# A change to a kernel

A Trainium2 kernel in raw Bass. Each change is traced through the code before it is run; then its result is given, and at the end why.

## The inputs

From the reference program:

~~~python
kernel_name = 'mk_vit_tower_d1_tok_img2048_r4_07efa1'
~~~

The reference program's inputs, by name, type and shape:

~~~text
x: float32 [16, 192, 64, 2]
L0_tok_log_dt: float32 [192]
L0_tok_B_ri: float32 [192, 64, 2]
L0_tok_inv_A_real: float32 [192, 64]
L0_tok_A_imag: float32 [192, 64]
L0_attn_W_in: float32 [2048, 512]
L0_attn_conv_w: float32 [1024, 1024]
L0_attn_W_x: float32 [160, 1024]
L0_attn_W_dt: float32 [1024, 128]
L0_attn_b_dt: float32 [1024]
L0_attn_D: float32 [1024]
L0_attn_W_out: float32 [512, 1024]
L0_ffn_W_gate: float32 [16, 512]
L0_ffn_W_qkv: float32 [1536, 512]
~~~

## The kernel

This version passes the check below. Parts that the changes do not touch are left out, as marked.

~~~python
import numpy as np
from contextlib import ExitStack
import concourse.bass as bass
from concourse import mybir
from concourse.alu_op_type import AluOpType as ALU
F32 = mybir.dt.float32
F32R = mybir.dt.float32r
BF16 = mybir.dt.bfloat16
F16 = mybir.dt.float16
ACT = mybir.ActivationFunctionType
AX = mybir.AxisListType.X
P = 128
ROWS, STEPS, MODES, LEN = 16, 192, 64, 512
NF = LEN // P
INTER = 1024
NI = INTER // P
HEADS, HD = 16, 32
EPS = 1e-5
NK, NA, NB = NF, 16, 8
NT = NA + NB + NK
SUB = 8
# ... lines 22 to 29 left out
CT = ROWS * CS
PAIRS = ROWS // 2
PT = 2 * STEPS
QB = 64
NQ = STEPS // QB
GATE_COLS, KV_BANK = HEADS, (336, 352, 352)
VC = 3 * HD + 1
# ... lines 37 to 67 left out
def tokens_stage(nc, t, tok, wc_hi, wc_lo, log_dt, a_imag, inv_a_real, b_ri, x_ri, w_x, conv_t, mults, sem):
    def sb(name, shape, dt=F32):
        return t.enter_context(nc.sbuf_tensor(name, shape, dt))
    H = STEPS
# ... lines 72 to 86 left out
    q1 = sb("q1", [P, H, NK])
    q2 = sb("q2", [P, H, NK])
    t1 = sb("t1", [P, 2, SUB, NA, NB])
    t2 = sb("t2", [P, 2, SUB, NA, NB])
# ... lines 91 to 96 left out
    banks = t.enter_context(nc.psum_tensor("wc_ps", [P, NF, 2, 512], F32))
# ... lines 98 to 163 left out
    def _(dve):
        links = [0]
        def link(ins):
            links[0] += 1
            ins.then_inc(chain, 1)
            dve.wait_ge(chain, links[0])
# ... lines 170 to 231 left out
        for kind in range(2):
# ... lines 233 to 267 left out
    def _(act):
# ... lines 269 to 275 left out
        na, nb = slice(0, NA), slice(NA, NA + NB)
# ... lines 277 to 305 left out
    def _(pe):
        def join(slot, first, last):
            for jc in range(NF):
                for ih in range(2):
                    ins = nc.tensor.matmul(banks[:, jc, ih, :], wx_s[:, slot, jc * P:(jc + 1) * P],
# ... lines 311 to 327 left out
        with pe.Fori(0, ROUNDS // 2) as i:
            for b in range(2):
# ... lines 330 to 333 left out
                for h in range(SUB):
                    ins = nc.tensor.matmul(banks[:, 0, b, 64 * h:64 * h + 64],
# ... lines 336 to 340 left out
def mlp_stage(nc, t, tok, wc_hi, wc_lo, w_z, w_out, skip_d, sem):
# ... lines 342 to 354 left out
    sq = sb("sq", [P, NF, CT])
# ... lines 356 to 358 left out
    xn_hi = sb("xn_hi", [P, NF, CT], F32R)
    xn_lo = sb("xn_lo", [P, NF, CT], F32R)
# ... lines 361 to 374 left out
    summed = sem("mlp_summed")
    mean_done = sem("mlp_mean")
    centred = sem("mlp_centred")
    squared = sem("mlp_squared")
    sq_summed = sem("mlp_sq_summed")
    var_done = sem("mlp_var")
    std_ready = sem("mlp_std")
    rstd_ready = sem("mlp_rstd")
    xn_ready = sem("mlp_xn")
    xhi_ready = sem("mlp_xhi")
    xlo_ready = sem("mlp_xlo")
# ... lines 386 to 392 left out
    res_ready = sem("mlp_res")
# ... lines 394 to 406 left out
    def _(sp):
        sp.dma_start(skip[:, :], skip_d).then_inc(skip_in, 16)
        for q, (src, hi, lo) in enumerate(quarters()):
# ... lines 410 to 413 left out
    def _(act):
        for q, (src, hi, lo) in enumerate(quarters()):
# ... lines 416 to 423 left out
        def high(n):
            act.wait_ge(xn_ready, n + 1)
            for a in range(NF):
                nc.scalar.activation(xn_hi[:, a, :], cen[:, a, :], ACT.Copy).then_inc(xhi_ready, 1)
# ... lines 428 to 454 left out
    def _(dve):
        nc.vector.memset(mean_w[:, :], 1.0 / LEN).then_inc(ready, 1)
        nc.vector.memset(eps[:, :], EPS).then_inc(ready, 1)
        for q, (src, hi, lo) in enumerate(quarters()):
# ... lines 459 to 475 left out
        def low(n):
            for a in range(NF):
                dve.wait_ge(xhi_ready, NF * n + a + 1)
                nc.vector.tensor_tensor(xn_lo[:, a, :], cen[:, a, :], xn_hi[:, a, :].bitcast(F32), ALU.subtract).then_inc(xlo_ready, 1)
        def chunk_steps(n, more):
            for i in range(NI):
# ... lines 482 to 488 left out
                nc.vector.tensor_tensor(g_lo[:, i % 2, :], g[:, i % 2, :], g_hi[:, i % 2, :].bitcast(F32), ALU.subtract).then_inc(glo_ready, 1)
# ... lines 490 to 498 left out
            nc.vector.tensor_tensor(chunk(n), rows(y_ps[:, :, :]), chunk(n), ALU.add).then_inc(res_ready, 1)
# ... lines 500 to 509 left out
    def _(pe):
        def mean(n):
            pe.wait_ge(summed, n + 1)
            nc.tensor.matmul(mean_ps[:, :], mean_w[:, :], hsum[:, :], start=True, stop=True).then_inc(mean_done, 1)
        def var(n):
            pe.wait_ge(sq_summed, n + 1)
            nc.tensor.matmul(var_ps[:, :], mean_w[:, :], ssum[:, :], start=True, stop=True).then_inc(var_done, 1)
        def project(n, acc, hi, lo, i, wait):
            for a in range(NF):
                if wait:
                    pe.wait_ge(xhi_ready, NF * n + a + 1)
                    pe.wait_ge(xlo_ready, NF * n + a + 1)
                cols = slice(i * P, (i + 1) * P)
                nc.tensor.matmul(acc, hi[:, a, cols], xn_hi[:, a, :], start=(a == 0), stop=False)
                nc.tensor.matmul(acc, hi[:, a, cols], xn_lo[:, a, :], start=False, stop=False)
                ins = nc.tensor.matmul(acc, lo[:, a, cols], xn_hi[:, a, :], start=False, stop=(a == NF - 1))
            return ins
        def put_out(n, i):
            pe.wait_ge(ghi_ready, NI * n + i + 1)
            pe.wait_ge(glo_ready, NI * n + i + 1)
            for f in range(NF):
# ... lines 531 to 533 left out
                ins = nc.tensor.matmul(y_ps[:, f, :], wo_lo[:, i, cols], g_hi[:, i % 2, :], start=False, stop=(i == NI - 1))
            ins.then_inc(y_done, 1)
        def chunk_steps(n, more):
            for i in range(NI):
                if i:
                    pe.wait_ge(silu_ready, NI * n + i)
                project(n, z_ps[:, :], wz_hi, wz_lo, i, i == 0).then_inc(z_done, 1)
                if i:
                    pe.wait_ge(g_ready, NI * n + i)
                project(n, x_ps[:, :], wc_hi, wc_lo, i, False).then_inc(x_done, 1)
                if i:
                    put_out(n, i - 1)
                if more and i == 0:
                    mean(n + 1)
                if more and i == 3:
                    var(n + 1)
            put_out(n, NI - 1)
        pe.wait_ge(ready, 2)
        mean(0)
        var(0)
        pe.wait_ge(wlo, 4)
# ... lines 555 to 568 stand in the diff
def segments(j):
    return {0: [(False, 0, QB, 0)], 1: [(True, 0, P, 1)], 2: [(True, 0, P, 2), (False, P, QB, 3)]}[j]
def stage_three(nc, tok, w_q, w_kvg, ident_d, mask_d, diag_d, rev_d, out, sem, _):
    t3 = ExitStack()
    with t3:
        attention_stage(nc, t3, tok, w_q, w_kvg, ident_d, mask_d, diag_d, rev_d, out, sem)
class Links:
    def __init__(self, eng, sem, per, n):
        self.eng, self.sem, self.per, self.n, self.k = eng, sem, per, n, 0
    def __call__(self, ins):
        self.k += 1
        ins.then_inc(self.sem, 1)
        self.eng.wait_ge(self.sem, self.n * self.per + self.k)
def attention_stage(nc, t, tok, w_q, w_kvg, ident_d, mask_d, diag_d, rev_d, out, sem):
# ... lines 583 to 588 left out
    G = P // HD
# ... lines 590 to 601 left out
    NBLK = PT // QB
# ... lines 603 to 605 left out
    sq = sb("sq3", [P, NF, PT])
    rstd = hsum
    xn_hi = sb("xn3_hi", [P, NF, PT], F32R)
    xn_lo = sb("xn3_lo", [P, NF, PT], F32R)
    q_hi = sb("q_hi", [P, 2, 2, NBLK, 2, QB], F32R)
    q_lo = sb("q_lo", [P, 2, 2, NBLK, 2, QB], F32R)
    kb_hi = sb("kb_hi", [P, 2, G, PT], F32R)
    kb_lo = sb("kb_lo", [P, 2, G, PT], F32R)
    vb = sb("vb", [P, 2, 4, VC], BF16)
    res = sb("res", [P, 2, TILES, P])
    km = sb("km", [P, HEADS, HD])
    vm = sb("vm", [P, HEADS, HD])
    kex = flat(sq[:, :, :])[:, 0:G * P].rearrange("p (g k) -> p g k", k=P)
    krep = km[:, 4:4 + G, :]
    vsel = sb("vsel", [P, TOK_TILES, HD])
    one = sb("one", [P, 1])
    vblk = sb("vblk", [P, 4, HD])
    top = sb("top", [P, TOK_TILES])
# ... lines 624 to 640 left out
    fill = {name: fill_banks[:, bank, :] for name, bank in FILL_BANK.items()}
# ... lines 642 to 650 left out
    summed = sem("att_summed")
    mean_done = sem("att_mean")
    centred = sem("att_centred")
    squared = sem("att_squared")
    sq_summed = sem("att_sq_summed")
    var_done = sem("att_var")
    std_ready = sem("att_std")
    xn_ready = sem("att_xn")
    xhi_ready = sem("att_xhi")
    norm_step = sem("att_norm_step")
    rstd_ready = sem("att_rstd")
    top_ready = sem("gate_top")
    o_step = sem("o_step")
    xlo_ready = sem("att_xlo")
    q_done = sem("q_done")
    qhi_ready = sem("qhi_ready")
    qlo_ready = sem("qlo_ready")
    kv_done = sem("kv_done")
    shift_ready = sem("gate_shift")
    gexp_ready = sem("gate_exp")
    masked = sem("kv_masked")
    sum_step = sem("pool_sum_step")
    krep_ready = sem("krep_ready")
    kt_done = sem("kt_done")
    kex_ready = sem("kex_ready")
    kbhi_ready = sem("kbhi_ready")
    kblo_ready = sem("kblo_ready")
    vsel_ready = sem("vsel_ready")
    vblk_ready = sem("vblk_ready")
    vstep = sem("v_split_step")
    vb_ready = sem("vb_ready")
    res_done = sem("res_transposed")
    res_ready = sem("res_ready")
    link_proj = sem("proj_links")
    link_att = sem("att_links")
    s_done = sem("scores_done")
    less_ready = sem("less_ready")
# ... lines 688 to 705 left out
    def pair(n):
        return tok[:, :, bass.ds(2 * n, 2), :].rearrange("p a c s -> p a (c s)")
    def blocks(ap):
        return ap.rearrange("p (k q) -> p k q", q=QB)
    def tile(i):
        return i // (2 * NQ), i // NQ % 2, i % NQ
    def settle(eng):
        eng.sem_inc(settled_act if eng is nc.scalar else settled_pool, 1)
# ... lines 714 to 717 left out
    def _(sp):
# ... lines 719 to 722 left out
        for i, (src, hi, lo) in enumerate(pieces()):
            if i >= 2:
                sp.wait_ge(wlo, i - 1)
            sp.dma_start(landing(i, src.shape[1]), src).then_inc(w_in[i], 16)
        def load_pair(n):
            for g in range(NF):
                sp.dma_start(hpair[:, g // 2, :, g % 2, :], blocks(pair(n)[:, g, :])).then_inc(hpair_in, 16)
        sp.wait_ge(wlo, 6)
        load_pair(0)
        sp.wait_ge(res_ready, 3)
        load_pair(1)
        def pair_steps(p, b, more):
            if more:
                sp.wait_ge(res_ready, 3 * p + 6)
                load_pair(p + 2)
            for r in range(2):
                sp.wait_ge(o_ready, TILES * p + 6 * (r + 1) + OUT_CREDIT)
                for x in range(2):
                    for gh in range(2):
                        g = 2 * x + gh
                        dst = out[bass.ds(2 * p + r, 1), :, P * g:P * (g + 1)].rearrange("r (j q) f -> q (r j) f", q=QB)
                        sp.dma_start(dst, res[gh * QB:(gh + 1) * QB, b, 6 * r + NQ * x:6 * r + NQ * (x + 1), :]).then_inc(out_done[r], 16)
# ... lines 745 to 749 left out
        for r in range(2):
            sp.wait_ge(out_done[r], 64 * (PAIRS + 2))
    @block.gpsimd
    def _(pool):
        pool.sem_inc(o_ready, OUT_CREDIT)
        pool.sem_inc(out_done[0], 128)
        pool.sem_inc(out_done[1], 128)
        nc.gpsimd.memset(vblk[:, :, :], 0.0).then_inc(ready, 1)
        nc.gpsimd.memset(one[:, :], 1.0).then_inc(ready, 1)
        nc.gpsimd.memset(prob[:, :, :, QB:P], 0.0).then_inc(prob_set, 1)
        for b in range(2):
            nc.gpsimd.memset(vb[:, b, :, VC - 1:VC], 1.0).then_inc(ready, 1)
# ... lines 762 to 768 stand in the diff
        def sum_chunks(x, step, done):
            step(nc.gpsimd.tensor_tensor(hsum[:, :], x[:, 0, :], x[:, 1, :], add))
            settle(nc.gpsimd)
            step(nc.gpsimd.tensor_tensor(hsum[:, :], hsum[:, :], x[:, 2, :], add))
            settle(nc.gpsimd)
# ... lines 774 to 827 stand in the diff
            step.k = 3 * i
            pool.wait_ge(rsum_ready, TILES * p + i + 1)
            if i % 4 == 0:
                pool.wait_ge(res_ready, 3 * p + i // 4 + 1)
            y = yparts[:, e, :, :]
            v1 = y[:, :, 2 * HD:3 * HD]
            step(nc.gpsimd.tensor_tensor(v1, v1, y[:, :, HD:2 * HD], add))
            step(nc.gpsimd.tensor_tensor(v1, v1, y[:, :, 0:HD], add))
# ... lines 836 to 846 stand in the diff
        pool.wait_ge(ready, 8)
# ... lines 848 to 859 stand in the diff
        nc.scalar.activation(mask[:, :, :], mask_f.rearrange("p (g q) -> p g q", g=2), ACT.Copy).then_inc(ready, 1)
        nc.scalar.activation(ident_b[:, :], ident[:, 0:QB], ACT.Copy).then_inc(ready, 1)
        for i, (src, hi, lo) in enumerate(pieces()):
            act.wait_ge(w_in[i], 16)
            nc.scalar.activation(hi, landing(i, src.shape[1]), ACT.Copy).then_inc(whi, 1)
# ... lines 865 to 910 stand in the diff
            for wide, k0, keys, s in segments(i % NQ):
                s += 4 * (i // NQ)
                act.wait_ge(t_done, SEGS * p + s + 1)
                nc.scalar.activation(pt_hi[0:keys, s % 4, :], t_ps[0:keys, s % 2, :], ACT.Copy).then_inc(pthi_ready, 1)
        def keep_output(p, i):
# ... lines 916 to 934 stand in the diff
        act.wait_ge(ready, 8)
# ... lines 936 to 948 stand in the diff
        nc.vector.memset(eps[:, :], EPS).then_inc(ready, 1)
        dve.sem_inc(ptlo_ready, 2)
# ... lines 951 to 958 stand in the diff
            return x.rearrange("p (h d) -> p h d", d=HD)
        def norm(n, m):
            if m == AT_CENTRE:
                dve.wait_ge(mean_done, n + 1)
# ... lines 963 to 980 stand in the diff
                    tt = int(name[1])
# ... lines 982 to 996 stand in the diff
                logits = src[:, 0:HEADS]
                link(nc.vector.tensor_reduce(mx[:, :], logits, AX, ALU.max))
                nc.vector.tensor_scalar(below[:, :], logits, mx[:, :], None, ALU.subtract).then_inc(shift_ready, 1)
                dve.wait_ge(shift_ready, done + 1)
                link(nc.vector.scalar_tensor_tensor(tie[:, :], below[:, :], 0.0, rev[:, :], ALU.is_equal, ALU.mult))
                link(nc.vector.tensor_reduce(tie_mx[:, :], tie[:, :], AX, ALU.max))
                link(nc.vector.tensor_scalar(ind[:, :], tie[:, :], tie_mx[:, :], None, ALU.is_equal))
                if tt:
                    dve.wait_ge(kt_done, done)
                nc.vector.tensor_tensor(km[:, 0:10, :], by_head(src[:, 16:336]), over_heads(ind, slice(0, 10)), ALU.mult)\
                    .then_inc(masked, 1)
            if part == 1:
                nc.vector.tensor_tensor(km[:, 10:16, :], by_head(src[:, 0:192]), over_heads(ind, slice(10, 16)), ALU.mult)
                if tt:
                    dve.wait_ge(vsel_ready, done)
                nc.vector.tensor_tensor(vm[:, 0:5, :], by_head(src[:, 192:352]), over_heads(ind, slice(0, 5)), ALU.mult)\
                    .then_inc(masked, 1)
            if part == 2:
                nc.vector.tensor_tensor(vm[:, 5:16, :], by_head(src[:, 0:352]), over_heads(ind, slice(5, 16)), ALU.mult)\
# ... lines 1016 to 1033 stand in the diff
            dve.wait_ge(s_done, TILES * p + i + 1)
            for wide, k0, keys, s in segs:
                nc.vector.tensor_reduce(smax[:, e, int(k0 > 0), :], s_ps[:, s % 2, 0:G * keys].rearrange("p (g k) -> p g k", k=keys),
                                        AX, ALU.max).then_inc(link_att, 1)
            done = 5 * (i // NQ) + (1, 2, 4)[i % NQ]
            dve.wait_ge(link_att, 20 * p + done)
            if len(segs) == 2:
                nc.vector.tensor_tensor(smax[:, e, 0, :], smax[:, e, 0, :], smax[:, e, 1, :], ALU.max).then_inc(link_att, 1)
                dve.wait_ge(link_att, 20 * p + done + 1)
            for wide, k0, keys, s in segs:
                cols = slice(k0, k0 + keys)
                nc.vector.tensor_tensor(prob[:, e, :, cols], s_ps[:, s % 2, 0:G * keys].rearrange("p (g k) -> p g k", k=keys),
                                        smax[:, e, 0, :].unsqueeze(2).to_broadcast([P, G, keys]), ALU.subtract)\
                    .then_inc(less_ready, 1)
        def low(p, i):
            for wide, k0, keys, s in segments(i % NQ):
                s += 4 * (i // NQ)
                dve.wait_ge(pthi_ready, SEGS * p + s + 1)
                nc.vector.tensor_tensor(pt_lo[0:keys, s % 4, :], t_ps[0:keys, s % 2, :], pt_hi[0:keys, s % 4, :], ALU.subtract)\
                    .then_inc(ptlo_ready, 1)
# ... lines 1054 to 1069 stand in the diff
        dve.wait_ge(ready, 8)
# ... lines 1071 to 1083 stand in the diff
            nc.tensor.matmul(acc, lh, rh, start=first, stop=False)
            nc.tensor.matmul(acc, lh, rl, start=False, stop=False)
            return nc.tensor.matmul(acc, ll, rh, start=False, stop=last)
        def norm_fill(n, name):
            acc = fill[name][:, 0:PT]
            if name == "mean":
                pe.wait_ge(summed, n + 1)
                nc.tensor.matmul(acc, mean_w[:, :], hsum[:, :], start=True, stop=True).then_inc(mean_done, 1)
# ... lines 1092 to 1129 stand in the diff
                    for x in range(4):
                        r, gp, j = tile(4 * f + x)
                        ins = nc.tensor.transpose(src[:, x * P:(x + 1) * P], hpair[:, gp, NQ * r + j, :, :].rearrange("p g q -> p (g q)"),
                                                  ident[:, :])
                    ins.then_inc(res_done, 1)
                if name[0] == "q":
                    g = int(name[1])
                    cols = slice(g * P, (g + 1) * P)
                    for a in range(NF):
                        if g == 0:
                            pe.wait_ge(xlo_ready, NF * n + a + 1)
                        ins = three(src[:, 0:PT], wq_hi[:, a, cols], wq_lo[:, a, cols], xn_hi[:, a, :], xn_lo[:, a, :], a == 0, a == NF - 1)
                    ins.then_inc(q_done, 1)
                if name[0] == "k":
                    tt, part = int(name[1]), int(name[2])
                    c0 = sum(KV_BANK[:part])
                    cols = slice(c0, c0 + KV_BANK[part])
                    toks = slice(tt * P, (tt + 1) * P)
                    for a in range(NF):
                        ins = three(src[:, 0:KV_BANK[part]], xn_hi[:, a, toks], xn_lo[:, a, toks],
                                    wkv_hi[:, a, cols], wkv_lo[:, a, cols], a == 0, a == NF - 1)
                    ins.then_inc(kv_done, 1)
                if name[0] == "t":
                    pe.wait_ge(krep_ready, TOK_TILES * n + int(name[1]) + 1)
# ... lines 1154 to 1166 stand in the diff
                    ins = nc.tensor.matmul(acc[:, :, keys - QB:keys], flat(mask[:, :, :]), ident_b[:, :].unsqueeze(1).to_broadcast([P, G, QB]),
                                           start=False, stop=True)
            ins.then_inc(s_done, 1)
        def transposes_free(p, i):
            pe.wait_ge(p_ready, TILES * p + i + 1)
            pe.wait_ge(ptlo_ready, SEGS * p + 4 * (i // NQ) + segments(i % NQ)[-1][3] + 1)
        def transposes(p, i):
            for wide, k0, keys, s in segments(i % NQ):
                s += 4 * (i // NQ)
                cols = slice(0, P) if k0 == 0 else slice(k0, k0 + keys)
                for g in range(G):
                    ins = nc.tensor.transpose(t_ps[0:cols.stop - cols.start, s % 2, g * P:(g + 1) * P], prob[:, i % 2, g, cols], ident[:, :])
                ins.then_inc(t_done, 1)
# ... lines 1180 to 1187 stand in the diff
            for g in range(G):
                acc = y_ps[:, g * VC:(g + 1) * VC]
                for x, (wide, k0, keys, s) in enumerate(segs):
                    rows = slice(0, keys)
                    v = vb[rows, b, 2 * r + (k0 > 0), :]
                    nc.tensor.matmul(acc, pt_hi[rows, s, g * P:(g + 1) * P], v, start=(x == 0), stop=False)
# ... lines 1194 to 1213 stand in the diff
        norm_fill(0, "mean")
# ... lines 1215 to 1227 stand in the diff
    w_in = _np.asarray(inputs["L0_attn_W_in"])
    qkv = _np.asarray(inputs["L0_ffn_W_qkv"])
    width = LEN
    def chunks(w):
        return c(w.reshape(-1, P, w.shape[1]).transpose(1, 0, 2))
    wq, wk, wv = qkv[:width].T, qkv[width:2 * width].T, qkv[2 * width:].T
    kvg = _np.concatenate([_np.asarray(inputs["L0_ffn_W_gate"]).T, wk, wv], axis=1)
    q, k = _np.arange(QB), _np.arange(QB)
    mask_t = _np.zeros((P, 2, QB), _np.float32)
# ... lines 1237 to 1268 left out
~~~

## The check

Each version is built for the chip and then run in the instruction-level simulator with its race detector on. The run must end, and the outputs must be finite and agree with the reference within bounds. A version can fail by a data race, a semaphore race, a deadlock, NaN or inf, wrong values, a read of memory that it has not written, or a refusal by the build. The simulator fills memory that was never written with NaN and refuses most reads of bytes that still belong to an earlier tile.

## Change 1, to the kernel above

~~~diff
--- before.py
+++ after.py
@@ -555,14 +555,17 @@
         with pe.Fori(0, CHUNKS - 1) as n:
             chunk_steps(n, True)
         chunk_steps(CHUNKS - 1, False)
-FILLS = (("r0", 0), ("r1", 1), ("q0", 2), ("q1", 3), ("q2", 4), ("q3", 5), ("k00", 6), ("k01", 7), ("r2", 8),
-         ("k02", 9), ("t0", 10), ("mean", 10), ("k10", 11), ("k11", 12), ("k12", 14), ("t1", 15), ("var", 16),
-         ("k20", 16), ("k21", 17), ("k22", 18), ("t2", 20))
-FILL_BANK = {name: k % 3 for k, (name, _) in enumerate(FILLS)}
+FILLS = (("k20", 0, 0), ("k21", 1, 0), ("k22", 2, 0), ("r0", 3, 1), ("r1", 4, 1), ("r2", 5, 1), ("t2", 5, 0),
+         ("q0", 6, 1), ("q1", 7, 1), ("mean", 8, 2), ("k00", 9, 1), ("k01", 11, 1), ("k02", 12, 1), ("t0", 13, 1),
+         ("var", 14, 2), ("k10", 14, 1), ("k11", 15, 1), ("t1", 17, 1), ("k12", 18, 1), ("q2", 20, 1), ("q3", 22, 1))
+FILL_BANK = {name: k % 3 for k, (name, _, _) in enumerate(FILLS)}
 PLACES = 24
-AT_SUM, AT_CENTRE, AT_SQUARE, AT_SQ_SUM, AT_STD, AT_NORM, AT_SPLIT, AT_VALUES = 7, 11, 12, 13, 16, 17, 19, 21
-def fills_at(m):
-    return [name for name, place in FILLS if place == m]
+OWN = [name for name, _, ahead in FILLS if ahead == 0]
+AT_SUM, AT_CENTRE, AT_SQUARE, AT_SQ_SUM, AT_STD, AT_RSTD, AT_NORM = 5, 10, 11, 11, 15, 16, 20
+AT_SPLIT = 3
+AT_VALUES = {23: (0, 1), 4: (1, 0)}
+def fills_at(m, p, some):
+    return [(name, p + ahead) for name, place, ahead in FILLS if place == m and ahead in some]
 TILES = 2 * 2 * NQ
 SEGS = 16
 TOK_TILES = PT // P
@@ -762,7 +765,7 @@
         add = ALU.add
         SUM_STEPS = 2 * TOK_TILES * 3
         NORM_STEPS = 4
-        link = [None, None]
+        norm_link = [None]
         def halve(x, step):
             for half in (8, 4, 2):
                 step(nc.gpsimd.tensor_tensor(x[:, 0:half, :], x[:, 0:half, :], x[:, half:2 * half, :], add))
@@ -774,54 +777,63 @@
             nc.gpsimd.tensor_tensor(hsum[:, :], hsum[:, :], x[:, 3, :], add).then_inc(done, 1)
         def norm(n, m):
             if m == AT_SUM:
-                link[1] = Links(pool, norm_step, NORM_STEPS, n)
-                sum_chunks(pair(n), link[1], summed)
+                norm_link[0] = Links(pool, norm_step, NORM_STEPS, n)
+                sum_chunks(pair(n), norm_link[0], summed)
             if m == AT_SQ_SUM:
                 pool.wait_ge(squared, n + 1)
-                sum_chunks(sq, link[1], sq_summed)
+                sum_chunks(sq, norm_link[0], sq_summed)
             if m == AT_NORM:
                 pool.wait_ge(rstd_ready, n + 1)
                 settle(nc.gpsimd)
                 nc.gpsimd.tensor_tensor(pair(n), pair(n), rstd[:, :].unsqueeze(1).to_broadcast([P, NF, PT]), ALU.mult)\
                     .then_inc(xn_ready, 1)
-            if m == AT_SPLIT:
-                for a in range(NF):
-                    pool.wait_ge(xhi_ready, NF * n + a + 1)
-                    settle(nc.gpsimd)
-                    nc.gpsimd.tensor_tensor(xn_lo[:, a, :], pair(n)[:, a, :], xn_hi[:, a, :].bitcast(F32), ALU.subtract)\
-                        .then_inc(xlo_ready, 1)
-        def project(n, b, m, more):
-            if m == 0:
-                link[0] = Links(pool, sum_step, SUM_STEPS, n)
-            for name in fills_at(m):
+        def split(n):
+            for a in range(NF):
+                pool.wait_ge(xhi_ready, NF * n + a + 1)
+                settle(nc.gpsimd)
+                nc.gpsimd.tensor_tensor(xn_lo[:, a, :], pair(n)[:, a, :], xn_hi[:, a, :].bitcast(F32), ALU.subtract)\
+                    .then_inc(xlo_ready, 1)
+        def values(n, b, r):
+            pool.wait_ge(vblk_ready, 2 * n + r + 1)
+            step = Links(pool, vstep, 8, n)
+            step.k = 4 * r
+            blks = slice(2 * r, 2 * r + 2)
+            for part in range(3):
+                piece = vb[:, b, blks, (2 - part) * HD:(3 - part) * HD]
+                ins = nc.gpsimd.tensor_tensor(piece, vblk[:, blks, :], one[:, :].unsqueeze(2).to_broadcast([P, 2, HD]), ALU.mult)
+                if part == 2:
+                    ins.then_inc(vb_ready, 1)
+                else:
+                    step(ins)
+                    step(nc.gpsimd.tensor_tensor(vblk[:, blks, :], vblk[:, blks, :], piece, ALU.subtract))
+        def beside(p, b, m, some):
+            for name, n in fills_at(m, p, some):
+                nb = b if name in OWN else 1 - b
                 tt = int(name[1]) if name[0] in "kt" else 0
                 done = TOK_TILES * n + tt
+                step = Links(pool, sum_step, SUM_STEPS, n)
+                step.k = 6 * tt
                 if name[0] == "k" and name[2] == "1":
                     pool.wait_ge(masked, 3 * done + 2)
-                    halve(km, link[0])
+                    halve(km, step)
                     pair_of = [km[:, h, :].unsqueeze(1).to_broadcast([P, G, HD]) for h in range(2)]
                     nc.gpsimd.tensor_tensor(krep, pair_of[0], pair_of[1], add).then_inc(krep_ready, 1)
                 if name[0] == "k" and name[2] == "2":
+                    step.k += 3
                     pool.wait_ge(masked, 3 * done + 3)
-                    halve(vm, link[0])
+                    halve(vm, step)
                     nc.gpsimd.tensor_tensor(vsel[:, tt, :], vm[:, 0, :], vm[:, 1, :], add).then_inc(vsel_ready, 1)
                 if name[0] == "t":
                     pool.wait_ge(kbhi_ready, done + 1)
-                    nc.gpsimd.tensor_tensor(kb_lo[:, b, :, tt * P:(tt + 1) * P], kex,
-                                            kb_hi[:, b, :, tt * P:(tt + 1) * P].bitcast(F32), ALU.subtract).then_inc(kblo_ready, 1)
-            if m == AT_VALUES:
-                pool.wait_ge(vblk_ready, n + 1)
-                step = Links(pool, vstep, 4, n)
-                for part in range(3):
-                    piece = vb[:, b, :, (2 - part) * HD:(3 - part) * HD]
-                    ins = nc.gpsimd.tensor_tensor(piece, vblk[:, :, :], one[:, :].unsqueeze(2).to_broadcast([P, 4, HD]), ALU.mult)
-                    if part == 2:
-                        ins.then_inc(vb_ready, 1)
-                    else:
-                        step(ins)
-                        step(nc.gpsimd.tensor_tensor(vblk[:, :, :], vblk[:, :, :], piece, ALU.subtract))
-            if more:
-                norm(n + 1, m)
+                    nc.gpsimd.tensor_tensor(kb_lo[:, nb, :, tt * P:(tt + 1) * P], kex,
+                                            kb_hi[:, nb, :, tt * P:(tt + 1) * P].bitcast(F32), ALU.subtract).then_inc(kblo_ready, 1)
+            if m in AT_VALUES and AT_VALUES[m][1] in some:
+                r, ahead = AT_VALUES[m]
+                values(p + ahead, b if ahead == 0 else 1 - b, r)
+            if m == AT_SPLIT and 1 in some:
+                split(p + 1)
+            if 2 in some:
+                norm(p + 2, m)
         def finish(p, b, i):
             e = i % 2
             step = Links(pool, o_step, 3 * TILES, p)
@@ -836,11 +848,10 @@
             step(nc.gpsimd.tensor_tensor(v1, v1, rsum[:, e, :].unsqueeze(2).to_broadcast([P, G, HD]), ALU.mult))
             o = res[:, b, i, :].rearrange("p (g d) -> p g d", d=HD)
             nc.gpsimd.tensor_tensor(o, v1, o, add).then_inc(o_ready, 1)
-        def pair_steps(p, b, project_next, norm_next):
+        def pair_steps(p, b, some):
             for i in range(TILES):
-                if project_next:
-                    project(p + 1, 1 - b, 2 * i, norm_next)
-                    project(p + 1, 1 - b, 2 * i + 1, norm_next)
+                beside(p, b, 2 * i, some)
+                beside(p, b, 2 * i + 1, some)
                 if i > 0:
                     finish(p, b, i - 1)
             finish(p, b, TILES - 1)
@@ -848,12 +859,12 @@
         for m in range(PLACES):
             norm(0, m)
         for m in range(PLACES):
-            project(0, 0, m, True)
+            beside(-1, 1, m, (1, 2))
         with pool.Fori(0, PAIRS // 2 - 1) as i:
-            pair_steps(2 * i, 0, True, True)
-            pair_steps(2 * i + 1, 1, True, True)
-        pair_steps(PAIRS - 2, 0, True, False)
-        pair_steps(PAIRS - 1, 1, False, False)
+            pair_steps(2 * i, 0, (0, 1, 2))
+            pair_steps(2 * i + 1, 1, (0, 1, 2))
+        pair_steps(PAIRS - 2, 0, (0, 1))
+        pair_steps(PAIRS - 1, 1, (0,))
     @block.scalar
     def _(act):
         act.wait_ge(c_in, 64)
@@ -865,46 +876,49 @@
         def norm(n, m):
             if m == AT_SQUARE:
                 act.wait_ge(centred, n + 1)
-                if not (isinstance(n, int) and n == 0):
-                    act.wait_ge(kblo_ready, TOK_TILES * (n - 1) + 1)
+                if not isinstance(n, int) or n > 1:
+                    act.wait_ge(kblo_ready, TOK_TILES * (n - 1))
                 settle(nc.scalar)
                 nc.scalar.activation(sq[:, :, :], pair(n), ACT.Square).then_inc(squared, 1)
             if m == AT_STD:
                 act.wait_ge(var_done, n + 1)
                 nc.scalar.activation(rstd[:, :], fill["var"][:, 0:PT], ACT.Sqrt, bias=eps[:, :]).then_inc(std_ready, 1)
-            if m == AT_SPLIT:
-                act.wait_ge(xn_ready, n + 1)
-                if not (isinstance(n, int) and n == 0):
-                    act.wait_ge(kv_done, 3 * TOK_TILES * n)
-                settle(nc.scalar)
-                for a in range(NF):
-                    nc.scalar.activation(xn_hi[:, a, :], pair(n)[:, a, :], ACT.Copy).then_inc(xhi_ready, 1)
-        def project(n, b, m, more):
-            for name in fills_at(m):
+        def split(n):
+            act.wait_ge(xn_ready, n + 1)
+            if not (isinstance(n, int) and n == 0):
+                act.wait_ge(kv_done, 3 * TOK_TILES * n)
+            settle(nc.scalar)
+            for a in range(NF):
+                nc.scalar.activation(xn_hi[:, a, :], pair(n)[:, a, :], ACT.Copy).then_inc(xhi_ready, 1)
+        def beside(p, b, m, some):
+            for name, n in fills_at(m, p, some):
+                nb = b if name in OWN else 1 - b
                 src = fill[name]
                 if name[0] == "r":
                     f = int(name[1])
                     act.wait_ge(res_done, 3 * n + f + 1)
                     for r in sorted({4 * f // 6, (4 * f + 3) // 6}):
                         act.wait_ge(out_done[r], 64 * (n + 1))
-                    nc.scalar.activation(res[:, b, 4 * f:4 * f + 4, :], src.rearrange("p (i f) -> p i f", i=4), ACT.Copy)\
+                    nc.scalar.activation(res[:, nb, 4 * f:4 * f + 4, :], src.rearrange("p (i f) -> p i f", i=4), ACT.Copy)\
                         .then_inc(res_ready, 1)
                 if name[0] == "q":
                     g = int(name[1])
                     act.wait_ge(q_done, NF * n + g + 1)
-                    nc.scalar.activation(q_hi[:, b, g // 2, :, g % 2, :], blocks(src[:, 0:PT]), ACT.Copy).then_inc(qhi_ready, 1)
+                    nc.scalar.activation(q_hi[:, nb, g // 2, :, g % 2, :], blocks(src[:, 0:PT]), ACT.Copy).then_inc(qhi_ready, 1)
                 if name[0] == "k" and name[2] == "0":
                     act.wait_ge(shift_ready, TOK_TILES * n + int(name[1]) + 1)
                     nc.scalar.activation(gexp[:, :], below[:, :], ACT.Exp, accum_out=gsum[:, :]).then_inc(gexp_ready, 1)
                 if name[0] == "t":
                     tt = int(name[1])
                     act.wait_ge(kex_ready, TOK_TILES * n + tt + 1)
-                    nc.scalar.activation(kb_hi[:, b, :, tt * P:(tt + 1) * P], kex, ACT.Copy).then_inc(kbhi_ready, 1)
-            if more:
-                norm(n + 1, m)
+                    nc.scalar.activation(kb_hi[:, nb, :, tt * P:(tt + 1) * P], kex, ACT.Copy).then_inc(kbhi_ready, 1)
+            if m == AT_SPLIT and 1 in some:
+                split(p + 1)
+            if 2 in some:
+                norm(p + 2, m)
         def exps(p, i):
             segs = segments(i % NQ)
-            act.wait_ge(less_ready, SEGS * p + 4 * (i // NQ) + segs[-1][3] + 1)
+            act.wait_ge(less_ready, SEGS * p + 4 * (i // NQ) + segs[-1][3] + 3)
             keys = slice(0, segs[-1][1] + segs[-1][2])
             nc.scalar.activation(prob[:, i % 2, :, keys], prob[:, i % 2, :, keys], ACT.Exp, scale=SCALE).then_inc(p_ready, 1)
         def high(p, i):
@@ -916,19 +930,17 @@
             act.wait_ge(y_done, TILES * p + i + 1)
             act.wait_ge(o_ready, TILES * p + i - 1 + OUT_CREDIT)
             nc.scalar.activation(flat(yparts[:, i % 2, :, :]), y_ps[:, 0:G * VC], ACT.Copy).then_inc(y_read, 1)
-        def pair_steps(p, b, project_next, norm_next):
+        def pair_steps(p, b, some):
             for i in range(TILES):
-                high(p, i)
+                beside(p, b, 2 * i, some)
                 if i + 1 < TILES:
                     exps(p, i + 1)
-                elif project_next:
+                elif 1 in some:
                     exps(p + 1, 0)
-                if project_next:
-                    project(p + 1, 1 - b, 2 * i, norm_next)
+                high(p, i)
                 if i:
                     keep_output(p, i - 1)
-                if project_next:
-                    project(p + 1, 1 - b, 2 * i + 1, norm_next)
+                beside(p, b, 2 * i + 1, some)
             keep_output(p, TILES - 1)
         act.sem_inc(y_read, 1)
         act.wait_ge(prob_set, 1)
@@ -936,13 +948,13 @@
         for m in range(PLACES):
             norm(0, m)
         for m in range(PLACES):
-            project(0, 0, m, True)
+            beside(-1, 1, m, (1, 2))
         exps(0, 0)
         with act.Fori(0, PAIRS // 2 - 1) as i:
-            pair_steps(2 * i, 0, True, True)
-            pair_steps(2 * i + 1, 1, True, True)
-        pair_steps(PAIRS - 2, 0, True, False)
-        pair_steps(PAIRS - 1, 1, False, False)
+            pair_steps(2 * i, 0, (0, 1, 2))
+            pair_steps(2 * i + 1, 1, (0, 1, 2))
+        pair_steps(PAIRS - 2, 0, (0, 1))
+        pair_steps(PAIRS - 1, 1, (0,))
     @block.vector
     def _(dve):
         nc.vector.memset(mean_w[:, :], 1.0 / LEN).then_inc(ready, 1)
@@ -951,8 +963,8 @@
         for i, (src, hi, lo) in enumerate(pieces()):
             dve.wait_ge(whi, i + 1)
             nc.vector.tensor_tensor(lo, landing(i, src.shape[1]), hi.bitcast(F32), ALU.subtract).then_inc(wlo, 1)
-        PROJ_LINKS = TOK_TILES * 4 + 2
-        links = [None]
+        dve.sem_inc(less_ready, 2)
+        PROJ_LINKS = 4 * TOK_TILES + 2 * 2
         def over_heads(x, heads):
             return x[:, heads].unsqueeze(2).to_broadcast([P, heads.stop - heads.start, HD])
         def by_head(x):
@@ -963,18 +975,17 @@
                 dve.wait_ge(hpair_in, 64 * (n + 1))
                 nc.vector.tensor_tensor(pair(n), pair(n), fill["mean"][:, 0:PT].unsqueeze(1).to_broadcast([P, NF, PT]),
                                         ALU.subtract).then_inc(centred, 1)
-            if m == AT_STD:
+            if m == AT_RSTD:
                 dve.wait_ge(std_ready, n + 1)
                 nc.vector.reciprocal(rstd[:, :], rstd[:, :]).then_inc(rstd_ready, 1)
-        def project(n, b, m, more):
-            if m == 0:
-                links[0] = Links(dve, link_proj, PROJ_LINKS, n)
-            for name in fills_at(m):
+        def beside(p, b, m, some):
+            for name, n in fills_at(m, p, some):
+                nb = b if name in OWN else 1 - b
                 if name[0] == "q":
                     g = int(name[1])
                     dve.wait_ge(qhi_ready, NF * n + g + 1)
-                    nc.vector.tensor_tensor(q_lo[:, b, g // 2, :, g % 2, :], blocks(fill[name][:, 0:PT]),
-                                            q_hi[:, b, g // 2, :, g % 2, :].bitcast(F32), ALU.subtract).then_inc(qlo_ready, 1)
+                    nc.vector.tensor_tensor(q_lo[:, nb, g // 2, :, g % 2, :], blocks(fill[name][:, 0:PT]),
+                                            q_hi[:, nb, g // 2, :, g % 2, :].bitcast(F32), ALU.subtract).then_inc(qlo_ready, 1)
                 if name[0] == "k":
                     select(n, int(name[1]), int(name[2]), fill[name])
                 if name[0] == "t":
@@ -982,15 +993,17 @@
                     dve.wait_ge(kt_done, TOK_TILES * n + tt + 1)
                     if tt:
                         dve.wait_ge(kblo_ready, TOK_TILES * n + tt)
-                        dve.wait_ge(sq_summed, n + 2 if more else n + 1)
+                    dve.wait_ge(sq_summed, p + 2 if name in OWN or 2 not in some else p + 3)
                     nc.vector.tensor_tensor(kex, fill[name][:, 0:P].unsqueeze(1).to_broadcast([P, G, P]),
                                             diag[:, :].unsqueeze(2).to_broadcast([P, G, P]), ALU.mult).then_inc(kex_ready, 1)
-            if m == AT_VALUES:
-                shift_values(n)
-            if more:
-                norm(n + 1, m)
+            if m in AT_VALUES and AT_VALUES[m][1] in some:
+                r, ahead = AT_VALUES[m]
+                shift_values(p + ahead, r)
+            if 2 in some:
+                norm(p + 2, m)
         def select(n, tt, part, src):
-            link = links[0]
+            link = Links(dve, link_proj, PROJ_LINKS, n)
+            link.k = 4 * tt + (2 if tt == TOK_TILES - 1 else 0)
             done = TOK_TILES * n + tt
             dve.wait_ge(kv_done, 3 * done + part + 1)
             if part == 0:
@@ -1016,18 +1029,22 @@
                     .then_inc(masked, 1)
                 dve.wait_ge(gexp_ready, done + 1)
                 nc.vector.reciprocal(top[:, tt:tt + 1], gsum[:, :]).then_inc(top_ready, 1)
-        def shift_values(n):
-            link = links[0]
-            dve.wait_ge(vsel_ready, TOK_TILES * (n + 1))
-            dve.wait_ge(top_ready, TOK_TILES * (n + 1))
-            link(nc.vector.tensor_tensor(vsel[:, :, :], vsel[:, :, :], top[:, :].unsqueeze(2).to_broadcast([P, TOK_TILES, HD]), ALU.mult))
-            nc.vector.tensor_copy(vblk[:, 0, :], vsel[:, 0, :])
-            nc.vector.tensor_copy(vblk[0:QB, 1, :], vsel[0:QB, 1, :])
-            nc.vector.tensor_copy(vblk[0:QB, 2, :], vsel[QB:P, 1, :])
-            nc.vector.tensor_copy(vblk[QB:P, 2, :], vsel[0:QB, 2, :])
-            link(nc.vector.tensor_copy(vblk[0:QB, 3, :], vsel[QB:P, 2, :]))
+        def shift_values(n, r):
+            link = Links(dve, link_proj, PROJ_LINKS, n)
+            link.k = (4 * (TOK_TILES - 1), 4 * TOK_TILES + 2)[r]
+            dve.wait_ge(vsel_ready, TOK_TILES * n + r + 2)
+            dve.wait_ge(top_ready, TOK_TILES * n + r + 2)
+            new = (slice(0, 2), slice(2, 3))[r]
+            link(nc.vector.tensor_tensor(vsel[:, new, :], vsel[:, new, :],
+                                         top[:, new].unsqueeze(2).to_broadcast([P, new.stop - new.start, HD]), ALU.mult))
+            if r == 0:
+                nc.vector.tensor_copy(vblk[:, 0, :], vsel[:, 0, :])
+                link(nc.vector.tensor_copy(vblk[0:QB, 1, :], vsel[0:QB, 1, :]))
+            else:
+                nc.vector.tensor_copy(vblk[0:QB, 2, :], vsel[QB:P, 1, :])
+                nc.vector.tensor_copy(vblk[QB:P, 2, :], vsel[0:QB, 2, :])
+                link(nc.vector.tensor_copy(vblk[0:QB, 3, :], vsel[QB:P, 2, :]))
             dve.sem_inc(vblk_ready, 1)
-            assert link.k == PROJ_LINKS, link.k
         def softmax(p, i):
             e = i % 2
             segs = segments(i % NQ)
@@ -1054,16 +1071,15 @@
         def invert_sum(p, i):
             dve.wait_ge(y_read, TILES * p + i + 2)
             nc.vector.reciprocal(rsum[:, i % 2, :], yparts[:, i % 2, :, VC - 1]).then_inc(rsum_ready, 1)
-        def pair_steps(p, b, project_next, norm_next):
+        def pair_steps(p, b, some):
             for i in range(TILES):
-                low(p, i)
                 if i + 1 < TILES:
                     softmax(p, i + 1)
-                elif project_next:
+                elif 1 in some:
                     softmax(p + 1, 0)
-                if project_next:
-                    project(p + 1, 1 - b, 2 * i, norm_next)
-                    project(p + 1, 1 - b, 2 * i + 1, norm_next)
+                beside(p, b, 2 * i, some)
+                low(p, i)
+                beside(p, b, 2 * i + 1, some)
                 if i:
                     invert_sum(p, i - 1)
             invert_sum(p, TILES - 1)
@@ -1071,13 +1087,13 @@
         for m in range(PLACES):
             norm(0, m)
         for m in range(PLACES):
-            project(0, 0, m, True)
+            beside(-1, 1, m, (1, 2))
         softmax(0, 0)
         with dve.Fori(0, PAIRS // 2 - 1) as i:
-            pair_steps(2 * i, 0, True, True)
-            pair_steps(2 * i + 1, 1, True, True)
-        pair_steps(PAIRS - 2, 0, True, False)
-        pair_steps(PAIRS - 1, 1, False, False)
+            pair_steps(2 * i, 0, (0, 1, 2))
+            pair_steps(2 * i + 1, 1, (0, 1, 2))
+        pair_steps(PAIRS - 2, 0, (0, 1))
+        pair_steps(PAIRS - 1, 1, (0,))
     @block.tensor
     def _(pe):
         def three(acc, lh, ll, rh, rl, first, last):
@@ -1092,38 +1108,39 @@
             else:
                 pe.wait_ge(sq_summed, n + 1)
                 nc.tensor.matmul(acc, mean_w[:, :], hsum[:, :], start=True, stop=True).then_inc(var_done, 1)
-        def bank_free(n, k, more):
-            if k < 3:
-                if isinstance(n, int) and n == 0:
-                    return
-                n = n - 1
-            name = FILLS[k - 3][0]
-            if name in ("mean", "var") and not more:
-                name = FILLS[k - 6][0]
-            kind, last = name[0], int(name[1]) if name[1].isdigit() else 0
+        def bank_free(p, k, some):
+            while True:
+                k -= 3
+                name, _, ahead = FILLS[k]
+                if k < 0:
+                    if isinstance(p, int) and p < 0:
+                        return
+                    ahead -= 1
+                elif ahead not in some:
+                    continue
+                break
+            kind, n = name[0], p + ahead
             if kind == "r":
-                pe.wait_ge(res_ready, 3 * n + last + 1)
+                pe.wait_ge(res_ready, 3 * n + int(name[1]) + 1)
             elif kind == "q":
-                pe.wait_ge(qlo_ready, NF * n + last + 1)
+                pe.wait_ge(qlo_ready, NF * n + int(name[1]) + 1)
             elif kind == "k":
-                pe.wait_ge(masked, 3 * (TOK_TILES * n + last) + int(name[2]) + 1)
+                pe.wait_ge(masked, 3 * (TOK_TILES * n + int(name[1])) + int(name[2]) + 1)
             elif kind == "t":
-                pe.wait_ge(kex_ready, TOK_TILES * n + last + 1)
-        def project(n, b, m, more):
-            for k, (name, place) in enumerate(FILLS):
-                if place != m:
+                pe.wait_ge(kex_ready, TOK_TILES * n + int(name[1]) + 1)
+            elif name == "mean":
+                pe.wait_ge(centred, n + 1)
+            elif name == "var":
+                pe.wait_ge(std_ready, n + 1)
+        def beside(p, b, m, some):
+            for k, (name, place, ahead) in enumerate(FILLS):
+                if place != m or ahead not in some:
                     continue
-                if name in ("mean", "var") and not more:
-                    continue
-                bank_free(n, k, more)
-                before = FILLS[k - 3][0] if k >= 3 else ""
-                if more and before == "mean":
-                    pe.wait_ge(centred, n + 2)
-                if more and before == "var":
-                    pe.wait_ge(std_ready, n + 2)
+                bank_free(p, k, some)
+                n = p + ahead
                 src = fill[name]
                 if name in ("mean", "var"):
-                    norm_fill(n + 1, name)
+                    norm_fill(n, name)
                 if name[0] == "r":
                     f = int(name[1])
                     pe.wait_ge(hpair_in, 64 * n + 64)
@@ -1154,13 +1171,15 @@
                     nc.tensor.transpose(src[:, 0:P], flat(krep), ident[:, :]).then_inc(kt_done, 1)
         def scores(p, b, i):
             r, gp, j = tile(i)
-            if i == 0:
-                pe.wait_ge(kblo_ready, TOK_TILES * (p + 1))
-                pe.wait_ge(qlo_ready, NF * (p + 1))
+            if i in (0, TILES // 2):
+                pe.wait_ge(kblo_ready, TOK_TILES * p + r + 2)
+            if i in (0, NQ):
+                pe.wait_ge(qlo_ready, NF * p + 2 * gp + 2)
             qh, ql = (q[:, b, gp, NQ * r + j, :, :].rearrange("p g q -> p (g q)") for q in (q_hi, q_lo))
             for wide, k0, keys, s in segments(j):
                 ks = slice(STEPS * r + k0, STEPS * r + k0 + keys)
                 acc = s_ps[:, s % 2, 0:G * keys].rearrange("p (g k) -> p g k", k=keys)
+                pe.wait_ge(less_ready, SEGS * p + 4 * (i // NQ) + s + 1)
                 masked_here = (keys + k0) == QB * (j + 1)
                 ins = three(acc, qh, ql, kb_hi[:, b, :, ks], kb_lo[:, b, :, ks], True, not masked_here)
                 if masked_here:
@@ -1180,8 +1199,8 @@
         def values(p, b, i):
             r, gp, j = tile(i)
             segs = segments(j)
-            if i == 0:
-                pe.wait_ge(vb_ready, p + 1)
+            if i in (0, TILES // 2):
+                pe.wait_ge(vb_ready, 2 * p + r + 1)
             pe.wait_ge(y_read, TILES * p + i + 1)
             last_seg = SEGS * p + 4 * (i // NQ) + segs[-1][3] + 1
             pe.wait_ge(ptlo_ready, last_seg + 2)
@@ -1194,20 +1213,18 @@
                     ins = nc.tensor.matmul(acc[:, HD:VC], pt_lo[rows, s, g * P:(g + 1) * P], v[:, HD:VC], start=False,
                                            stop=(x == len(segs) - 1))
             ins.then_inc(y_done, 1)
-        def pair_steps(p, b, project_next, norm_next):
+        def pair_steps(p, b, some):
             for i in range(TILES):
+                if i + 1 < TILES:
+                    scores(p, b, i + 1)
+                elif 1 in some:
+                    scores(p + 1, 1 - b, 0)
+                beside(p, b, 2 * i, some)
                 transposes_free(p, i)
                 transposes(p, i)
-                if i + 1 < TILES:
-                    scores(p, b, i + 1)
-                elif project_next:
-                    scores(p + 1, 1 - b, 0)
-                if project_next:
-                    project(p + 1, 1 - b, 2 * i, norm_next)
                 if i:
                     values(p, b, i - 1)
-                if project_next:
-                    project(p + 1, 1 - b, 2 * i + 1, norm_next)
+                beside(p, b, 2 * i + 1, some)
             values(p, b, TILES - 1)
         pe.wait_ge(ready, 8)
         pe.wait_ge(wlo, 6)
@@ -1215,13 +1232,13 @@
         norm_fill(0, "var")
         pe.wait_ge(std_ready, 1)
         for m in range(PLACES):
-            project(0, 0, m, True)
+            beside(-1, 1, m, (1, 2))
         scores(0, 0, 0)
         with pe.Fori(0, PAIRS // 2 - 1) as i:
-            pair_steps(2 * i, 0, True, True)
-            pair_steps(2 * i + 1, 1, True, True)
-        pair_steps(PAIRS - 2, 0, True, False)
-        pair_steps(PAIRS - 1, 1, False, False)
+            pair_steps(2 * i, 0, (0, 1, 2))
+            pair_steps(2 * i + 1, 1, (0, 1, 2))
+        pair_steps(PAIRS - 2, 0, (0, 1))
+        pair_steps(PAIRS - 1, 1, (0,))
 def layout(inputs):
     import numpy as _np
     c = _np.ascontiguousarray
~~~

### Trace

1. Hunks in order.
 - FILLS: triples (name, place, ahead); bank is k % 3 over 21 fills; new AT_* places; OWN = k20, k21, k22, t2.
 - Pool: `link` becomes `norm_link`; `split`, `values`, `beside` replace parts of `norm` and `project`; SUM_STEPS and vstep counts are set by tile and by r; `pair_steps` takes `some`.
 - Act: the sq guard becomes `kblo_ready` ≥ 3(n-1); split is moved; `exps` waits `less_ready` +3; high comes after exps.
 - DVE: a credit of 2 on `less_ready`; PROJ_LINKS 16; AT_RSTD; the t fill's `sq_summed` wait leaves the `if tt`; `shift_values` is split by r.
 - PE: `bank_free` searches back; `scores` waits `less_ready`, `kblo_ready`, `qlo_ready` in halves; `values` waits `vb_ready` in halves; scores are issued before transposes.

2. Constants: PAIRS = 8, TILES = 12, TOK_TILES = 3, SEGS = 16, NF = 4. The prologue is p = -1 with (1, 2). The Fori runs 3 trips, p = 0..5, with (0, 1, 2). Then p = 6 runs (0, 1) and p = 7 runs (0,).

3. Fill banks. Does the order wrap? 21 is a multiple of 3, so k20 follows k12, k21 follows q2 and k22 follows q3 in the same bank. At p = -1, r0 steps back to k20 (not in `some`), then to index -3, and returns. At p = 6, k02 skips mean and reaches t2; t1 skips var and reaches k01. At p = 7, t2 skips r0 and reaches k20. Each lands on the true last user, and `if kind == ...` waits on that reader. Closed.

4. Scores. Segment S = 16p + 4(i // 3) + s uses bank s % 2. `pe.wait_ge(less_ready, SEGS * p + 4 * (i // NQ) + s + 1)` with a credit of 2 asks that S-1 segments be complete, so S-2 is read. First trip: S = 0 waits 1, met by the credit. Act's `+ 3` is the old +1 plus the credit. Closed.

5. Attention order in one iteration: scores(i+1), softmax(i+1), place 2i, exps(i+1), transposes(i), high(i), low(i), values(i-1), keep_output(i-1), place 2i+1, invert_sum(i-1), finish(i-1). Each engine's program follows this order, so the attention calls form no cycle. Does softmax(i+1) overwrite a `prob` slot still being transposed? The slot was read by transposes(i-1); DVE's low(i-1) waited `pthi_ready`, which Act raised after `t_done`. Closed.

6. Links. `select` makes 4 links (mx, tie, tie_mx, ind). Tiles 0 and 1 give 1..8, shift r = 0 gives 9..10, tile 2 starts at 8 + 2 = 10 and gives 11..14, shift r = 1 gives 15..16. PROJ_LINKS = 16. Pool sum links: 6 per tile, k1 using the first three and k2 the next three, 18 per pair. vstep: 4 for each r, 8 per pair. All are monotone in issue order.

7. Values. r = 0 runs at place 23 for p+1, needing tiles 0 and 1 (`vsel_ready` ≥ 3n + 2, k12 at place 18). r = 1 runs at place 4, needing tile 2 (k22 at place 2). `vsel[QB:P, 1]` is scaled at place 23 and is not rewritten before place 18 of the next step, so r = 1 reads it scaled. PE asks 2p + 1 before i = 0 and 2p + 2 before i = 6. Closed.

8. Keys and queries. scores(p, 6) needs tile 2 and is issued in iteration 5; t2 is at place 5, iteration 2. scores(p+1, 0) is issued in iteration 11 and needs t1 (place 17), q0 and q1 (places 6 and 7). q2 and q3 (20, 22) are needed only at i = 3. Closed.

9. Split at place 3 rewrites `xn_hi` after `kv_done` ≥ 9(p+1), which is k22 of pair p at place 2. `xn_ready` for p+1 came from place 20 of the previous step. Closed.

10. The norm of p+2: sum 5, mean 8, centre 10, square and second sum 11, var 14, std 15, reciprocal 16, scaling 20. `hsum`, also `rstd`, is handed on through mean_done → centred → squared, then var_done. `load_pair(p+2)` needs `res_ready` 3p + 6, given by place 5. Closed.

11. `kex` aliases `sq`. Act's square at place 11 for n = p+2 waits `kblo_ready` ≥ 3(p+1), covering t2 of pair p. At p = 6 there is no norm; can t0 overwrite t2's `kex` early? t0 waits `kt_done`, which follows `krep_ready`, raised by a Pool instruction after t2's `kb_lo` subtraction. By the Trainium skill's GPSIMD page each core does its share of one instruction before the next, and an instruction completes only when all eight have. Closed.

12. Now the reverse guard, in DVE's t branch: `dve.wait_ge(sq_summed, p + 2 if name in OWN or 2 not in some else p + 3)`. It now runs for every t fill. Who increments `sq_summed`? Only `sum_chunks(sq, norm_link[0], sq_summed)`, whose last instruction adds 1 per norm. Norms run for n = 0 (prologue), n = 1 (p = -1), and n = 2..7 (p = 0..5): 8 in total.
 - p = -1, t0 and t1: wait 2; norms 0 and 1 have run by place 11. Met.
 - p = 0, t2: wait 2, met; t0, t1: wait 3, met at place 11.
 - p = 5, t2: wait 7, met; t0, t1: wait 8, met by norm 7.
 - p = 6, t2: wait 8, met; t0, t1: 2 is not in (0, 1), wait 8, met.
 - p = 7, t2: in OWN, ahead 0 is in (0,), place 5 is visited at i = 2. Wait 9.
 
13. Could a credit supply the ninth? The printed credits are on `o_ready`, `out_done`, `less_ready`, `ptlo_ready` and `y_read`. A credit on `sq_summed` would also let `pe.wait_ge(sq_summed, n + 1)` for var pass before its sum. The removed line took `n + 2 if more else n + 1`, which topped out at 8; the OWN arm has no such reduction. At p = 7 `2 in some` is false, so Pool never reaches `norm` again.

14. Consequence: DVE stops at t2 of pair 7. `kex_ready` never reaches 24, so Act waits for it in its own t2 branch; `kbhi_ready` and `kblo_ready` stop at 23. PE's scores(7, 6) waits `kblo_ready` ≥ 3·7 + 3 = 24 for ever, and SP never gets its last `o_ready`.

15. Weighing: the other places closed by their waits, with no race found in the earlier pairs. The unreachable wait is independent of schedule: 9 asked, 8 given. The forecast is a hang in the last pair, after correct progress through the seven before it.

Verdict before the run: it deadlocks (chance of passing: 3 in 100).

### Result

The version deadlocked.

~~~text
DeadlockException: Deadlock detected!
simulate(): machine quiescent with 40 timeline(s) still parked — deadlock:
  core 0 I-1864: parked on SemWait { wait: SyncWait { sync_type: semaphore, id: 211, ant_name: Some("o_ready"), wait_mode: sem_ge_imm, wait_value: Some(114), wait_reg: None }, receive_overhead_ns: 0 }
  core 0 I-3116: parked on SemWait { wait: SyncWait { sync_type: semaphore, id: 192, ant_name: Some("kbhi_ready"), wait_mode: sem_ge_imm, wait_value: Some(24), wait_reg: None }, receive_overhead_ns: 35 }
  core 0 I-3994: parked on SemWait { wait: SyncWait { sync_type: semaphore, id: 191, ant_name: Some("kex_ready"), wait_mode: sem_ge_imm, wait_value: Some(24), wait_reg: None }, receive_overhead_ns: 8 }
[cut]
~~~

## Trying a fix

Step 12 found this fault. DVE's t2 branch asks `sq_summed` for 9 in pair 7, where 8 norms exist. I-3116 (`kbhi_ready` 24) and `kex_ready` 24 follow; SP's 114 for `o_ready` likewise. Without place ahead 1, t2 must ask p + 1, the last norm.

~~~diff
--- before.py
+++ after.py
@@ -994,5 +994,6 @@
                     if tt:
                         dve.wait_ge(kblo_ready, TOK_TILES * n + tt)
-                    dve.wait_ge(sq_summed, p + 2 if name in OWN or 2 not in some else p + 3)
+                    norms = 1 + int(1 in some) + int(2 in some and name not in OWN)
+                    dve.wait_ge(sq_summed, p + norms)
                     nc.vector.tensor_tensor(kex, fill[name][:, 0:P].unsqueeze(1).to_broadcast([P, G, P]),
                                             diag[:, :].unsqueeze(2).to_broadcast([P, G, P]), ALU.mult).then_inc(kex_ready, 1)
~~~

The waits stay 2 for p = -1, p + 2 for t2 and p + 3 for t0 and t1 in p = 0..5, and 8 throughout p = 6; only t2 of pair 7 drops from 9 to 8, which norm 7 supplies. That still orders `kex` behind the last sum over `sq`. The new risk is what the stop hid: the last pair's tail after place 5. Its bank search, value waits and `out_done` totals recount correctly, so a pass is likely. Chance of passing: 88 in 100.

The patched version passed the check.

The pass confirms that 8 suffices in pair 7 and that the tail after place 5 closes; it does not test the printed waits one by one, and the patched version was not run on a chip. The patch cures the fault: norm 7 is the last to read `sq`, so waiting for 8 still orders `kex` behind it. It takes back no part of the change, and no other line had to be altered for the version to pass.

## Why change 1 failed

The rule is that a wait for more than all the increments its semaphore receives never passes; it follows from the code. The Trainium skill's page on debugging hangs lists unsatisfiable semaphore waits as a cause, so a chip would hang too; not run. Before the change, `project` was not called for any pair beyond the last, and its `n + 2 if more else n + 1` fell back to the final norm once none followed.

The trace in hindsight. Steps 12 and 13 hold and decide the case. Step 14 has one false part: "PE's scores(7, 6) waits `kblo_ready`". DVE stops at place 5 of iteration 2, having finished softmax up to tile 3. That is five segments of pair 7, so `less_ready` is 112 + 5 + 2 = 119. In scores(7, 5) the second segment waits for 112 + 4 + 3 + 1 = 120, so PE parks there and never reaches scores(7, 6). The printed lines of the message show neither PE's wait nor DVE's wait for `sq_summed`; the latter follows from the count, and the patch, which lowers only that wait, bears it out. The patched version passed, so the tail of pair 7 held no second fault that the check finds.

To carry over. When a software pipeline is re-staged and a wait looks ahead to a later pair, count all increments of its semaphore and compare the total with the value asked in each peeled last call.
